# A change to a kernel

A Trainium2 kernel in Tile for eight cores. Each change is traced through the code before it is run; then its result is given, and at the end why.

## The inputs

From the reference program:

~~~python
kernel_name = 'mk_hybrid_d1_jaxref_r8_21788d'
~~~

The reference program's inputs, by name, type and shape, before any split over the cores:

~~~text
L0_attn_a_x: bfloat16 [2, 1024, 256]
L0_attn_a_wq: bfloat16 [256, 256]
L0_attn_a_wk: bfloat16 [256, 64]
L0_attn_a_wv: bfloat16 [256, 64]
L0_attn_a_wo: bfloat16 [256, 256]
L0_attn_b_Wq: bfloat16 [256, 256]
L0_attn_b_bq: bfloat16 [256]
L0_attn_b_Wk: bfloat16 [256, 256]
L0_attn_b_bk: bfloat16 [256]
L0_attn_b_Wv: bfloat16 [256, 256]
L0_attn_b_bv: bfloat16 [256]
L0_attn_b_Wo: bfloat16 [256, 256]
L0_attn_b_bo: bfloat16 [256]
L0_ffn_w_gate_up: bfloat16 [2048, 256]
L0_ffn_w_down: bfloat16 [256, 1024]
~~~

## The kernel

This version passes the check below.

~~~python
from itertools import chain
import ml_dtypes
import numpy as np
import concourse.bass as bass
import concourse.tile as tile
from concourse import mybir
BF = mybir.dt.bfloat16
F32 = mybir.dt.float32
F16 = mybir.dt.float16
ACTF = mybir.ActivationFunctionType
ALU = mybir.AluOpType
AX = mybir.AxisListType
NEG = -1.0e30
PARTS = ((0, 160), (160, 256))
NSUB = (2, 1)
SPLIT = PARTS[0][1] // 32
BANKS = ((tuple(range(5)),), ((0, 1, 2, 7), (3, 4, 5, 6)))
def pieces(part, bank):
    lo, hi = PARTS[part]
    out, off = [], 0
    for j in BANKS[part][bank]:
        q0 = max(lo, 32 * j)
        out.append((j, off, q0 - lo, hi - q0))
        off += hi - q0
    return out, off
def _f16(a):
    return np.ascontiguousarray(a).astype(np.float16)
def _tables():
    freq = 10000.0 ** (-(np.arange(4) * (2.0 / 8)))
    row = np.arange(128) % 32
    d, quad = row // 4, row % 4
    sign = np.where(d % 2 == 0, -1.0, 1.0)
    def tab(pos, is_b):
        ph = pos[None, :] * freq[d // 2][:, None]
        return np.where(is_b[:, None], sign[:, None] * np.sin(ph), np.cos(ph))
    tk = tab(np.arange(1024).astype(np.float64), quad % 2 == 1)
    percore = np.zeros((4, 128, 256))
    mask = np.zeros((4, 128, 288))
    kap = np.arange(128)
    tau = np.arange(128) % 32
    kb = 4 * (kap % 32) + kap // 32
    for i in range(4):
        percore[i] = tab(4.0 * np.arange(256) + i, quad >= 2)
        mask[i, :, 0:128] = np.where(kap[None] <= 4 * tau[:, None] + i, 0, NEG)
        mask[i, :, 128:256] = np.where(kb[None] <= 4 * tau[:, None] + i, 0, NEG)
        mask[i, :, 256:288] = tau[:, None] == np.arange(32)[None]
    return _f16(tk), _f16(percore), mask.astype(ml_dtypes.bfloat16)
def drive(main, *sides):
    for _ in main:
        for side in sides:
            next(side, None)
def drain(gen):
    for _ in gen:
        pass
def input_shard_spec():
    return {"L0_attn_a_x": ("core_a", None, None)}
def kernel(tc, ins, outs):
    _Kernel(tc, ins, outs).run()
class _Kernel:
    def __init__(self, tc, ins, outs):
        self.tc, self.nc, self.ins, self.out = tc, tc.nc, ins, outs[0]
    def run(self):
        tc, nc = self.tc, self.nc
        with (
            tc.sbuf_pool(name="const", bufs=1) as cp,
            tc.sbuf_pool(name="work", bufs=2) as wp,
            tc.psum_pool(name="ps", bufs=1) as pp,
            tc.tile_pool(name="dram", bufs=1, space=bass.MemoryType.DRAM) as dp,
            nc.allow_non_contiguous_dma(reason="small bias loads"),
        ):
            self.cp, self.wp, self.pp, self.dp = cp, wp, pp, dp
            self.loads()
            self.acc = pp.tile([128, 2, 256], F32, name="acc", tag="acc", bufs=1)
            self.nacc = 0
            self.pend = []
            self.done = 0
            self.ybusy = False
            with tc.manual_schedule(engines={mybir.EngineType.PE, mybir.EngineType.DVE, mybir.EngineType.Activation, mybir.EngineType.Pool}):
                self.body()
    def body(self):
        proj = self.project_a()
        next(proj)
        first = chain(self.tail_a(0), self.project_b(0))
        drive(self.attention_a(0), proj, first)
        drain(proj)
        drive(self.attention_a(1), first)
        self.flush()
        second = self.tail_a(1)
        for _ in first:
            next(second)
        drive(self.attention_b(0), second)
        self.flush()
        drain(second)
        first = self.tail_b(0)
        proj = self.project_b(1)
        next(proj)
        drive(self.attention_b(1), proj, first)
        self.flush()
        second = self.tail_b(1)
        for _ in second:
            next(first, None)
        drain(first)
    def loads(self):
        nc, cp, ins = self.nc, self.cp, self.ins
        tk_np, pc_np, mk_np = _tables()
        mk_d = nc.inline_tensor(mk_np, "masks")
        tk_d = nc.inline_tensor(tk_np, "rope_k")
        pc_d = nc.inline_tensor(pc_np, "percore")
        id_d = nc.inline_tensor(_f16(np.eye(128)), "ident")
        idb_d = nc.inline_tensor(np.eye(128).astype(ml_dtypes.bfloat16), "identb")
        self.pid = nc.partition_id()
        self.i = i = self.pid % 4
        self.b = self.pid // 4
        x = ins["L0_attn_a_x"]
        self.x_all = cp.tile([128, 8, 256], BF, name="x_all")
        xv = x[0].rearrange("(j p) d -> p j d", p=128)
        self.w3 = cp.tile([128, 2, 384], BF, name="w3")
        self.xT = cp.tile([128, 2, 1024], BF, name="xT")
        self.tk = cp.tile([128, 1024], F16, name="tk")
        self.pc = cp.tile([128, 256], F16, name="pc")
        self.mk = cp.tile([128, 288], BF, name="mk")
        self.ident = cp.tile([128, 128], F16, name="ident")
        S = SPLIT
        nc.sync.dma_start(out=self.x_all[:, 0:S], in_=xv[:, 0:S])
        for k, (n, a, b) in enumerate((("wk", 256, 320), ("wq", 0, 256), ("wv", 320, 384))):
            nc.scalar.dma_start(out=self.w3[:, :, a:b], in_=ins["L0_attn_a_" + n].rearrange("(c p) n -> p c n", p=128))
        nc.sync.dma_start_transpose(out=self.xT[:, :, 0 : 128 * S], in_=x[0, 0 : 128 * S])
        self.identb = cp.tile([128, 128], BF, name="identb")
        nc.scalar.dma_start(out=self.identb[:], in_=idb_d[:])
        nc.scalar.dma_start(out=self.tk[:], in_=tk_d[:])
        nc.sync.dma_start(out=self.x_all[:, S:8], in_=xv[:, S:8])
        nc.sync.dma_start_transpose(out=self.xT[:, :, 128 * S :], in_=x[0, 128 * S :])
        nc.sync.dma_start(out=self.ident[:], in_=id_d[:])
        nc.gpsimd.dma_start(
            out=self.pc[:], in_=pc_d[bass.ds(i, 1)].rearrange("o p f -> (o p) f")
        )
        nc.gpsimd.dma_start(
            out=self.mk[:], in_=mk_d[bass.ds(i, 1)].rearrange("o p f -> (o p) f")
        )
        self.ones = cp.tile([128, 128], BF, name="ones")
        nc.vector.memset(self.ones[:], 1.0 / 256)
        self.eps = cp.tile([128, 1], F32, name="eps")
        nc.vector.memset(self.eps[:], 1e-5)
        self.half = cp.tile([128, 8], F32, name="half")
        nc.vector.memset(self.half[:], -0.5)
        self.vauga = cp.tile([128, 8, 8, 32], BF, name="vauga")
        nc.vector.memset(self.vauga[:, :, :, 8:32], 1.0)
        warm = self.pp.tile([128, 128], F32, name="warm", tag="s", bufs=3)
        for _ in range(60):
            nc.tensor.matmul(warm[:], self.ones[:], self.ones[:], start=True, stop=True)
        zero = cp.tile([128, 1024], BF, name="zero")
        nc.gpsimd.memset(zero[:], 0.0)
        self.on = [cp.tile([128, 8, 32], F16, name=f"on{k}") for k in range(2)]
        self.bqk = cp.tile([128, 2, 4], BF, name="bqk")
        self.wox = cp.tile([128, 8, 256], BF, name="wox")
        for t in (self.wox, *self.on, self.bqk):
            nc.gpsimd.memset(t[:], 0.0)
        self.x_own = []
        self.x2 = [None, None]
        self.hG = [None, None]
        self.sent = [False, False]
        self.KTb = cp.tile([128, 4, 1024], F16, name="KTb")
        self.QTb = cp.tile([128, 4, 256], F16, name="QTb")
        self.hB = cp.tile([128, 2, 1024], F16, name="hB")
        self.OTb = cp.tile([128, 4, 256], F16, name="OTb")
        self.vaugb = cp.tile([128, 8, 16, 32], BF, name="vaugb")
        self.rs = cp.tile([128, 8], F32, name="rsx")
        wo = ins["L0_attn_a_wo"].rearrange("(L g s d) n -> L g d s n", L=2, g=4, s=4)
        for L in range(2):
            for g in range(4):
                nc.sync.dma_start(out=self.wox[32 * g : 32 * g + 8, 4 * L : 4 * L + 4], in_=wo[L, g])
        self.wgu = cp.tile([128, 2, 2048], BF, name="wgu")
        nc.sync.dma_start_transpose(out=self.wgu[:], in_=ins["L0_ffn_w_gate_up"][:])
        self.wd = cp.tile([128, 8, 256], BF, name="wd")
        nc.sync.dma_start_transpose(out=self.wd[:], in_=ins["L0_ffn_w_down"][:])
        self.wqb, self.wkb = (cp.tile([128, 2, 512], BF, name=n) for n in ("wqb", "wkb"))
        for w, dst in (("Wq", self.wqb), ("Wk", self.wkb)):
            pad = self.dp.tile([16, 32 * 256], BF, name="pad" + w)
            nc.sync.dma_start(out=pad[:].rearrange("h (c f) -> (h c) f", c=8), in_=zero[:, 0:1024])
            nc.sync.dma_start(
                out=pad[:, 0:4096], in_=ins["L0_attn_b_" + w].rearrange("(h d) n -> h (d n)", d=16)
            )
            nc.sync.dma_start_transpose(out=dst[:], in_=pad[:].rearrange("h (d n) -> (h d) n", n=256))
        self.wvb = cp.tile([128, 2, 256], BF, name="wvb")
        nc.sync.dma_start_transpose(out=self.wvb[:], in_=ins["L0_attn_b_Wv"][:])
        pad = self.dp.tile([256, 512], BF, name="padWo")
        nc.sync.dma_start(out=pad[:].rearrange("(p c) f -> p (c f)", p=128), in_=zero[:, 0:1024])
        nc.sync.dma_start(
            out=pad[:].rearrange("n (h r) -> n h r", r=32)[:, :, 0:16],
            in_=ins["L0_attn_b_Wo"].rearrange("n (h d) -> n h d", d=16),
        )
        self.wob = cp.tile([128, 4, 256], BF, name="wob")
        nc.sync.dma_start_transpose(out=self.wob[:], in_=pad[:])
        for k, n in enumerate(("bq", "bk")):
            bv = ins["L0_attn_b_" + n].rearrange("(t g d) -> g d t", t=4, g=4)
            for g in range(4):
                nc.sync.dma_start(out=self.bqk[32 * g : 32 * g + 16, k], in_=bv[g])
        self.bvo = cp.tile([128, 2, 256], BF, name="bvo")
        nc.sync.dma_start(out=self.bvo[:, 0], in_=ins["L0_attn_b_bv"][:].partition_broadcast(128))
        nc.sync.dma_start(out=self.bvo[:, 1], in_=ins["L0_attn_b_bo"][:].partition_broadcast(128))
    def slot(self, shape, dt=F32, name="s"):
        return self.pp.tile(shape, dt, name=name, tag="s", bufs=3)
    def ln_T(self, src, part, tag, dt, dst):
        nc, wp = self.nc, self.wp
        ns = NSUB[part]
        n = (PARTS[part][1] - PARTS[part][0]) // ns
        st = wp.tile([n, ns, 6], F32, name="st" + tag, bufs=1)
        mv = wp.tile([n, ns, 2], F32, name="mv" + tag, bufs=1)
        rs = wp.tile([n, ns], F32, name="rs" + tag, bufs=1)
        h = wp.tile([n, ns, 256], dt, name="h" + tag, bufs=1)
        for k in range(ns):
            nc.vector.bn_stats(st[:, k], src[:, k])
        for k in range(ns):
            nc.vector.bn_aggr(mv[:, k], st[:, k])
        nc.gpsimd.tensor_scalar(rs[:], mv[:, :, 1], 1e-5, None, ALU.add)
        nc.gpsimd.tensor_tensor(rs[:], rs[:], self.half[0:n, 0:ns], ALU.pow)
        yield
        yield
        for k in range(ns):
            nc.vector.tensor_scalar(
                h[:, k], src[:, k], mv[:, k, 0:1], rs[:, k : k + 1], ALU.subtract, ALU.mult
            )
        yield
        ps = self.slot([128, 2, 1024], dt, "tp")
        for k in range(ns):
            for c in range(2):
                nc.tensor.transpose(
                    ps[:, c, n * k : n * k + n], h[:, k, 128 * c : 128 * c + 128], self.ident[0:n, 0:n]
                )
        yield
        nc.vector.tensor_copy(dst[:], ps[:, :, 0 : n * ns])
    def attend(self, part, T, hd, kt, qt, vaug, kv_of, ot, mask, scale):
        banks = BANKS[part]
        for t in range(T):
            half = self.nacc % 2
            self.nacc += 1
            for b in range(len(banks)):
                p = self.scores(part, t, b, kt, qt, mask, scale)
                self.pend.append((part, t, b, p, half, hd, vaug, kv_of, ot, b == len(banks) - 1))
                yield
                if len(self.pend) > 2:
                    self.pv(*self.pend.pop(0))
                yield
    def flush(self):
        while self.pend:
            self.pv(*self.pend.pop(0))
    def scores(self, part, t, b, kt, qt, mask, scale):
        nc, wp = self.nc, self.wp
        lo, hi = PARTS[part]
        pcs, W = pieces(part, b)
        ps = [self.slot([128, 2, 512]) for _ in range(2)]
        for j, off, q0, w in pcs:
            diag = 32 * j >= lo
            for g in range(4 if diag else 0):
                nc.tensor.matmul(
                    ps[g // 2][:, g % 2, off : off + 32],
                    mask[32 * g : 32 * g + 32],
                    self.mk[32 * g : 32 * g + 32, 256:288],
                    start=True,
                    stop=False,
                    skip_group_check=True,
                )
            for g in range(4):
                nc.tensor.matmul(
                    ps[g // 2][:, g % 2, off : off + w],
                    kt(g, t, j),
                    qt[32 * g : 32 * g + 32, t, lo + q0 : hi],
                    start=not diag,
                    stop=True,
                    skip_group_check=True,
                )
        out = []
        for pair in range(2):
            p = wp.tile([128, 2, W], BF, name="p", tag=f"p{part}", bufs=8)
            nc.scalar.activation(p[:], ps[pair][:, :, 0:W], ACTF.Exp, scale=scale)
            out.append(p)
        return out
    def pv(self, part, t, b, p, half, hd, vaug, kv_of, ot, last):
        nc, wp = self.nc, self.wp
        lo, hi = PARTS[part]
        nq = hi - lo
        acc = self.acc[:, half]
        jl = hi // 32 - 1
        pcs, W = pieces(part, b)
        for j, off, q0, w in pcs:
            for g in range(4):
                nc.tensor.matmul(
                    acc[32 * g : 32 * g + 32, q0:nq],
                    vaug[:, j, kv_of(g, t)],
                    p[g // 2][:, g % 2, off : off + w],
                    start=(j == 0),
                    stop=(j == jl),
                    skip_group_check=True,
                )
        if not last:
            return
        nb = nq // 32
        tr = wp.tile([128, nb, 32], F32, name="tr", tag=f"tr{part}")
        nc.vector.transpose(tr[:].rearrange("p a b -> p (a b)"), acc[:, 0:nq])
        rl = wp.tile([128, nb, 1], F32, name="rl", tag=f"rl{part}")
        nc.vector.reciprocal(rl[:], tr[:, :, hd : hd + 1])
        on = self.on[t % 2]
        nc.vector.tensor_tensor(
            on[:, 0:nb, 0:hd], tr[:, :, 0:hd], rl[:].to_broadcast([128, nb, hd]), ALU.mult
        )
        nc.vector.transpose(ot[:, t, lo:hi], on[:, 0:nb].rearrange("p a b -> p (a b)"))
        self.done += 1
    def out_proj(self, part, T, first, ot, w):
        lo, hi = PARTS[part]
        ns = NSUB[part]
        n = (hi - lo) // ns
        y = None
        for t in range(T):
            while self.done <= first + t:
                yield
            yield
            if y is None:
                while self.ybusy:
                    yield
                self.ybusy = True
                y = self.pp.tile([n, ns, 256], F32, name="y", tag="y", bufs=1)
            for a in range(ns):
                self.nc.tensor.matmul(
                    y[:, a],
                    ot[:, t, lo + n * a : lo + n * a + n],
                    w[:, t],
                    start=(t == 0 and a == 0),
                    stop=(t == T - 1),
                    skip_group_check=True,
                )
        return y
    def norm_ffn(self, x, part, dst, tag):
        nc, wp, pp = self.nc, self.wp, self.pp
        ns = NSUB[part]
        nq = PARTS[part][1] - PARTS[part][0]
        n = nq // ns
        hT = wp.tile([128, 2, nq], F16, name="hT" + tag, bufs=1)
        yield from self.ln_T(x, part, tag, F16, hT)
        yield
        hm = wp.tile([128, 8, nq], BF, name="hm" + tag, bufs=1)
        nb = 512 // (2 * nq)
        while self.ybusy:
            yield
        self.ybusy = True
        y = pp.tile([n, ns, 256], F32, name="y", tag="y", bufs=1)
        def down(ms, me):
            for m in range(ms, me):
                for a in range(ns):
                    nc.tensor.matmul(
                        y[:, a],
                        hm[:, m, n * a : n * a + n],
                        self.wd[:, m],
                        start=(m == 0 and a == 0),
                        stop=(m == 7),
                        skip_group_check=True,
                    )
        def gating(ps, sl, m0, th):
            nbk = sl.stop - sl.start
            L = nb * nq
            sg = wp.tile([128, nbk, L], F32, name="sg", tag=f"sg{part}")
            nc.vector.scalar_tensor_tensor(sg[:], th[:], 1.0, ps[:, sl, 0:L], ALU.add, ALU.mult)
            ms = m0 + sl.start * nb
            nc.vector.tensor_tensor(
                hm[:, ms : ms + nbk * nb].rearrange("p (b m) q -> p b (m q)", b=nbk),
                sg[:], ps[:, sl, L : 2 * L], ALU.mult,
            )
            return ms, ms + nbk * nb
        later = []
        for m0 in range(0, 8, 2 * nb):
            ps = self.slot([128, 2, 512], F32, "gu")
            v = ps[:, :, 0 : 2 * nb * nq].rearrange("p b (k m q) -> p b k m q", k=2, m=nb)
            for b in range(2):
                for mm in range(nb):
                    m = m0 + b * nb + mm
                    for k in range(2):
                        for c in range(2):
                            nc.tensor.matmul(
                                v[:, b, k, mm],
                                self.wgu[:, c, 1024 * k + 128 * m : 1024 * k + 128 * m + 128],
                                hT[:, c],
                                start=(c == 0),
                                stop=(c == 1),
                            )
            todo = []
            for sl in [slice(0, 2)] if nb == 1 else [slice(0, 1), slice(1, 2)]:
                th = wp.tile([128, sl.stop - sl.start, nb * nq], F32, name="th", tag=f"th{part}")
                nc.scalar.activation(th[:], ps[:, sl, 0 : nb * nq], ACTF.Tanh, scale=0.5)
                todo.append((ps, sl, m0, th))
            yield
            later += [gating(*q) for q in todo]
            yield
            while len(later) > 1:
                down(*later.pop(0))
        while later:
            down(*later.pop(0))
        yield
        nc.vector.scalar_tensor_tensor(dst[:], y[:], 0.5, x[:], ALU.mult, ALU.add)
        self.ybusy = False
    def project_a(self):
        nc, cp, wp = self.nc, self.cp, self.wp
        x = self.ins["L0_attn_a_x"]
        cm = self.slot([128, 384])
        for c in range(2):
            nc.tensor.matmul(cm[:], self.ones[:], self.w3[:, c], start=(c == 0), stop=(c == 1))
        wck = cp.tile([128, 2, 128], F16, name="wck")
        wcq = cp.tile([128, 2, 256], F16, name="wcq")
        def stats(a, b):
            mv = wp.tile([128, b - a, 2], F32, name="mvx", tag=f"mvx{a}", bufs=1)
            st = wp.tile([128, b - a, 6], F32, name="stx", tag=f"stx{a}", bufs=1)
            for j in range(a, b + 1):
                if j < b:
                    nc.vector.bn_stats(st[:, j - a], self.x_all[:, j])
                if j > a:
                    nc.vector.bn_aggr(mv[:, j - a - 1], st[:, j - a - 1])
            return mv
        rs = self.rs
        tkr = cp.tile([128, 1024], F16, name="tkr")
        pcr = cp.tile([128, 256], F16, name="pcr")
        xTo = cp.tile([128, 2, 256], BF, name="xTo")
        def spread(a, b):
            rh = wp.tile([128, 2, b - a], BF, name="rh", tag=f"rh{a}", bufs=1)
            nc.vector.tensor_copy(rh[:, 0], rs[:, a:b])
            nc.vector.tensor_tensor(rh[:, 1], rs[:, a:b], rh[:, 0], ALU.subtract)
            bc = self.slot([128, 8, 128])
            for j in range(b - a):
                for h in range(2):
                    nc.tensor.matmul(
                        bc[:, j],
                        rh[:, h, j : j + 1].to_broadcast([128, 128]),
                        self.identb[:],
                        start=(h == 0),
                        stop=(h == 1),
                    )
            return bc[:, 0 : b - a].rearrange("p j f -> p (j f)")
        def tables(a, b, bcf):
            nc.vector.tensor_tensor(tkr[:, 128 * a : 128 * b], self.tk[:, 128 * a : 128 * b], bcf, ALU.mult)
            nc.vector.tensor_tensor(
                pcr[:, 32 * a : 32 * b], self.pc[:, 32 * a : 32 * b], self.owned(bcf), ALU.mult
            )
        mv0 = stats(0, SPLIT)
        nc.scalar.activation(rs[:, 0:SPLIT], mv0[:, :, 1], ACTF.Sqrt, bias=self.eps[:])
        nc.vector.reciprocal(rs[:, 0:SPLIT], rs[:, 0:SPLIT])
        bcf = spread(0, SPLIT)
        nc.vector.tensor_tensor(
            wck[:], self.w3[:, :, 256:], cm[:, 256:].unsqueeze(1).to_broadcast([128, 2, 128]), ALU.subtract
        )
        nc.vector.tensor_tensor(
            wcq[:], self.w3[:, :, 0:256], cm[:, 0:256].unsqueeze(1).to_broadcast([128, 2, 256]), ALU.subtract
        )
        tables(0, SPLIT, bcf)
        wkx = cp.tile([128, 2, 2, 4, 8, 4], F16, name="wkx")
        for c in range(2):
            o = wkx[:, c].rearrange("p L g d (r q) -> p (L g d) r q", r=2)
            w = wck[:, c, 0:64]
            nc.scalar.copy(o[:, :, :, 0], w.unsqueeze(2).to_broadcast([128, 64, 2]))
            oe = wkx[:, c].rearrange("p L g (e f) (r q) -> p (L g e) f r q", f=2, r=2)
            we = w.rearrange("p (e f) -> p e f", f=2)
            for f in range(2):
                nc.scalar.copy(oe[:, :, f, :, 1], we[:, :, 1 - f : 2 - f].to_broadcast([128, 32, 2]))
        wqx = cp.tile([128, 2, 2, 4, 4, 8, 4], F16, name="wqx")
        for s in range(4):
            o = wqx[:, :, :, s].rearrange("p c L g d q -> p (c L) g d q")
            w = wcq[:].rearrange("p c (L g s d) -> p (c L) g s d", L=2, g=4, s=4)[:, :, :, s]
            nc.gpsimd.tensor_copy(o[:, :, :, :, 0:2], w.unsqueeze(4).to_broadcast([128, 4, 4, 8, 2]))
            we = w.rearrange("p k g (e f) -> p k g e f", f=2)
            oe = o.rearrange("p k g (e f) q -> p k g e f q", f=2)
            for f in range(2):
                nc.gpsimd.tensor_copy(
                    oe[:, :, :, :, f, 2:4], we[:, :, :, :, 1 - f : 2 - f].to_broadcast([128, 4, 4, 4, 2])
                )
        n0 = PARTS[0][1]
        for c in range(2):
            nc.scalar.copy(xTo[:, c, 0:n0], self.owned(self.xT[:, c, 0 : 4 * n0]))
        KT = self.KTa = cp.tile([128, 2, 1024], F16, name="KTa")
        QT = self.QTa = cp.tile([128, 8, 256], F16, name="QTa")
        self.OTa = cp.tile([128, 8, 256], F16, name="OTa")
        def keys(L):
            ps = self.slot([128, 2, 512], F32, "kps")
            for n in range(2):
                for c in range(2):
                    nc.tensor.matmul(
                        ps[:, n, 0 : 2 * n0],
                        wkx[:, c, L].rearrange("p g d q -> p (g d q)"),
                        self.xT[:, c, 2 * n0 * n : 2 * n0 * n + 2 * n0],
                        start=(c == 0),
                        stop=(c == 1),
                    )
            nc.vector.tensor_tensor(
                KT[:, L, 0 : 4 * n0].rearrange("p (n w) -> p n w", n=2),
                ps[:, :, 0 : 2 * n0],
                tkr[:, 0 : 4 * n0].rearrange("p (n w) -> p n w", n=2),
                ALU.mult,
            )
        def queries(t0, n, part):
            lo, hi = PARTS[part]
            ps = self.slot([128, n, hi - lo], F32, "qps")
            for k in range(n):
                L, s = divmod(t0 + k, 4)
                for c in range(2):
                    nc.tensor.matmul(
                        ps[:, k],
                        wqx[:, c, L, s].rearrange("p g d q -> p (g d q)"),
                        xTo[:, c, lo:hi],
                        start=(c == 0),
                        stop=(c == 1),
                    )
            nc.vector.tensor_tensor(
                QT[:, t0 : t0 + n, lo:hi],
                ps[:],
                pcr[:, lo:hi].unsqueeze(1).to_broadcast([128, n, hi - lo]),
                ALU.mult,
            )
        def values(a, b):
            vps = self.slot([128, 8, 64], F32, "vps")
            for j in range(a, b):
                for c in range(2):
                    nc.tensor.matmul(
                        vps[:, j],
                        self.xT[:, c, 128 * j : 128 * j + 128],
                        wck[:, c, 64:128],
                        start=(c == 0),
                        stop=(c == 1),
                    )
            nc.vector.tensor_tensor(
                self.vauga[:, a:b, :, 0:8],
                vps[:, a:b].rearrange("p j (k d) -> p j k d", d=8),
                rs[:, a:b].unsqueeze(2).unsqueeze(3).to_broadcast([128, b - a, 8, 8]),
                ALU.mult,
            )
        for part, (lo, hi) in enumerate(PARTS):
            ns = NSUB[part]
            n = (hi - lo) // ns
            t = cp.tile([n, ns, 256], BF, name=f"x_own{part}")
            xo = x.rearrange("o (t r) d -> (o r) t d", r=4)
            for a in range(ns):
                nc.gpsimd.dma_start(
                    out=t[:, a],
                    in_=xo[bass.ds(self.i, 1), lo + n * a : lo + n * a + n].rearrange("o t d -> (o t) d"),
                )
            self.x_own.append(t)
        nc.gpsimd.memset(self.vaugb[:, :, :, 16:32], 1.0)
        keys(0)
        queries(0, 2, 0)
        yield
        values(0, SPLIT)
        yield
        queries(2, 2, 0)
        yield
        mv1 = stats(SPLIT, 8)
        yield
        keys(1)
        yield
        queries(4, 2, 0)
        yield
        queries(6, 2, 0)
        yield
        for c in range(2):
            nc.gpsimd.tensor_copy(xTo[:, c, n0:], self.owned(self.xT[:, c, 4 * n0 :]))
        nc.gpsimd.tensor_scalar(rs[:, SPLIT:], mv1[:, :, 1], 1e-5, None, ALU.add)
        nc.gpsimd.tensor_tensor(rs[:, SPLIT:], rs[:, SPLIT:], self.half[:, SPLIT:], ALU.pow)
        yield
        yield
        bcf = spread(SPLIT, 8)
        yield
        tables(SPLIT, 8, bcf)
        yield
        values(SPLIT, 8)
        yield
        ps = self.slot([128, 2, 512], F32, "kps")
        nk = 4 * (256 - n0)
        for L in range(2):
            for c in range(2):
                nc.tensor.matmul(
                    ps[:, L, 0:nk],
                    wkx[:, c, L].rearrange("p g d q -> p (g d q)"),
                    self.xT[:, c, 4 * n0 :],
                    start=(c == 0),
                    stop=(c == 1),
                )
        nc.vector.tensor_tensor(
            KT[:, :, 4 * n0 :], ps[:, :, 0:nk], tkr[:, 4 * n0 :].unsqueeze(1).to_broadcast([128, 2, nk]), ALU.mult
        )
        yield
        queries(0, 4, 1)
        yield
        queries(4, 4, 1)
    def owned(self, ap):
        return ap.rearrange("p (t r) -> p t r", r=4)[:, :, bass.ds(self.i, 1)].rearrange("p t o -> p (t o)")
    def attention_a(self, part):
        KT = self.KTa
        return self.attend(
            part, 8, 8,
            lambda g, t, j: KT[32 * g : 32 * g + 32, t // 4, 128 * j : 128 * j + 128],
            self.QTa, self.vauga, lambda g, t: 4 * (t // 4) + g, self.OTa,
            self.mk[:, 0:128], 8 ** -0.5,
        )
    def tail_a(self, part):
        nc, cp, wp = self.nc, self.cp, self.wp
        lo, hi = PARTS[part]
        nq, ns = hi - lo, NSUB[part]
        n = nq // ns
        y = yield from self.out_proj(part, 8, 8 * part, self.OTa, self.wox)
        x1 = cp.tile([n, ns, 256], F32, name=f"x1_{part}")
        nc.vector.tensor_tensor(x1[:], y[:], self.x_own[part][:], ALU.add)
        self.ybusy = False
        x2 = self.x2[part] = cp.tile([n, ns, 256], F32, name=f"x2_{part}")
        yield from self.norm_ffn(x1, part, x2, f"f1{part}")
        hT3 = cp.tile([128, 2, nq], F16, name=f"hT3_{part}")
        yield from self.ln_T(x2, part, f"l3{part}", F16, hT3)
        hG = cp.tile([128, 8, 2 * nq], F16, name=f"hG{part}")
        self.bcast(hG, hT3[:].rearrange("p c f -> p (c f)"), f"h{part}")
        self.hG[part] = hG
        self.sent[part] = True
        QT = self.QTb
        for t2 in range(2):
            ps = self.slot([128, 2, 512], F32, "qb")
            for k in range(2):
                t = 2 * t2 + k
                for c in range(2):
                    nc.tensor.matmul(
                        ps[:, k, 0:nq],
                        self.wqb[:, c, 128 * t : 128 * t + 128],
                        hT3[:, c],
                        start=(c == 0),
                        stop=(c == 1),
                    )
            nc.vector.tensor_tensor(
                QT[:, 2 * t2 : 2 * t2 + 2, lo:hi],
                ps[:, :, 0:nq],
                self.bqk[:, 0, 2 * t2 : 2 * t2 + 2].unsqueeze(2).to_broadcast([128, 2, nq]),
                ALU.add,
            )
    def project_b(self, part):
        nc = self.nc
        lo, hi = PARTS[part]
        for _ in range(5 if part == 0 else 0):
            yield
        hG, KT, hB = self.hG[part], self.KTb, self.hB
        j0, j1 = lo // 32, hi // 32
        src = hG[:, bass.ds(self.b * 4, 4)].rearrange("p r (c j f) -> p r c j f", c=2, f=32)
        for c in range(2):
            nc.vector.tensor_copy(
                hB[:, c, 128 * j0 : 128 * j1].rearrange("p (j r f) -> p j r f", r=4, f=32),
                src[:, :, c].rearrange("p r j f -> p j r f"),
            )
        nk = 128 * (j1 - j0)
        w = nk // 2 if nk > 512 else nk
        def keys(t):
            ps = self.slot([128, 2, 512], F32, "kb")
            for m in range(nk // w):
                for c in range(2):
                    nc.tensor.matmul(
                        ps[:, m, 0:w],
                        self.wkb[:, c, 128 * t : 128 * t + 128],
                        hB[:, c, 128 * j0 + w * m : 128 * j0 + w * m + w],
                        start=(c == 0),
                        stop=(c == 1),
                    )
            o = KT[:, t, 128 * j0 : 128 * j1].rearrange("p (m w) -> p m w", w=w)
            if t % 2 == 0:
                nc.scalar.activation(o, ps[:, 0 : nk // w, 0:w], ACTF.Identity, bias=self.bqk[:, 1, t : t + 1])
            else:
                nc.vector.tensor_scalar(o, ps[:, 0 : nk // w, 0:w], self.bqk[:, 1, t : t + 1], None, ALU.add)
        def values(a, b):
            ps = self.slot([128, 4, 256], F32, "vb")
            for j in range(a, b):
                for c in range(2):
                    nc.tensor.matmul(
                        ps[:, j - a],
                        hB[:, c, 128 * j : 128 * j + 128],
                        self.wvb[:, c],
                        start=(c == 0),
                        stop=(c == 1),
                    )
            nc.vector.tensor_tensor(
                self.vaugb[:, a:b, :, 0:16],
                ps[:, 0 : b - a].rearrange("p k (h d) -> p k h d", d=16),
                self.bvo[:, 0].rearrange("p (h d) -> p h d", d=16).unsqueeze(1).to_broadcast([128, b - a, 16, 16]),
                ALU.add,
            )
        keys(0)
        yield
        if part == 0:
            values(0, 3)
            yield
            values(3, 5)
        else:
            values(5, 8)
        for t in range(1, 4):
            yield
            keys(t)
    def bcast(self, every, mine, stream):
        n = mine.shape[0]
        with self.tc.collective(
            replica_groups=[list(range(8))], shared_outs=[every[:]], sems=1, stream=stream
        ) as cc:
            (recv,) = cc.sems
            cc.remote_dma_broadcast_einops(every[:], mine, remote_sem=recv, repeat="R p f -> S p R f")
            cc.wait_inc(recv, 16, acquire=[every[:]])
    def attention_b(self, part):
        KT = self.KTb
        return self.attend(
            part, 4, 16,
            lambda g, t, j: KT[32 * g : 32 * g + 32, t, 128 * j : 128 * j + 128],
            self.QTb, self.vaugb, lambda g, t: 4 * t + g, self.OTb,
            self.mk[:, 128:256], 0.25,
        )
    def tail_b(self, part):
        nc, cp = self.nc, self.cp
        lo, hi = PARTS[part]
        nq, ns = hi - lo, NSUB[part]
        n = nq // ns
        y = yield from self.out_proj(part, 4, 16 + 4 * part, self.OTb, self.wob)
        x2b = cp.tile([n, ns, 256], F32, name=f"x2b{part}")
        nc.gpsimd.tensor_tensor(
            x2b[:], self.x2[part][:], self.bvo[0:n, 1].unsqueeze(1).to_broadcast([n, ns, 256]), ALU.add
        )
        x3 = cp.tile([n, ns, 256], F32, name=f"x3_{part}")
        nc.vector.tensor_tensor(x3[:], y[:], x2b[:], ALU.add)
        self.ybusy = False
        xo = cp.tile([n, ns, 256], BF, name=f"xo{part}")
        yield from self.norm_ffn(x3, part, xo, f"f2{part}")
        G = cp.tile([n, 8, ns * 256], BF, name=f"G{part}")
        self.bcast(G, xo[:].rearrange("p a d -> p (a d)"), f"o{part}")
        ov = self.out[:, 4 * lo : 4 * hi].rearrange("b (a p i) d -> b a p i d", a=ns, i=4)
        Gv = G[:].rearrange("p (b i) (a d) -> p b a i d", b=2, a=ns)
        for b in range(2):
            for a in range(ns):
                (nc.sync, nc.scalar)[(a + b) % 2 if ns == 1 else a].dma_start(out=ov[b, a], in_=Gv[:, b, a])
~~~

## The check

Each version is built for the chip and then run in the instruction-level simulator with its race detector on. The run must end, and the outputs must be finite and agree with the reference within bounds. A version can fail by a data race, a semaphore race, a deadlock, NaN or inf, wrong values, a read of memory that it has not written, or a refusal by the build. The simulator fills memory that was never written with NaN and refuses most reads of bytes that still belong to an earlier tile. Tile gives a tile its slot at its first write; tiles of one tag take their slots in the order in which the code first writes them, while other ready work may be reordered; a deadlock over slots is found when the kernel is built.

## Change 1, to the kernel above

~~~diff
--- before.py
+++ after.py
@@ -45,13 +45,19 @@
         mask[i, :, 128:256] = np.where(kb[None] <= 4 * tau[:, None] + i, 0, NEG)
         mask[i, :, 256:288] = tau[:, None] == np.arange(32)[None]
     return _f16(tk), _f16(percore), mask.astype(ml_dtypes.bfloat16)
-def drive(main, *sides):
-    for _ in main:
-        for side in sides:
-            next(side, None)
-def drain(gen):
-    for _ in gen:
-        pass
+TICK = (850, 610)
+class Side:
+    def __init__(self, gen):
+        self.gen, self.wake, self.over = gen, 0, False
+    def step(self, now):
+        if not self.over and now >= self.wake:
+            try:
+                self.wake = now + (next(self.gen) or 0)
+            except StopIteration:
+                self.over = True
+    def drain(self):
+        while not self.over:
+            self.step(self.wake)
 def input_shard_spec():
     return {"L0_attn_a_x": ("core_a", None, None)}
 def kernel(tc, ins, outs):
@@ -73,33 +79,44 @@
             self.acc = pp.tile([128, 2, 256], F32, name="acc", tag="acc", bufs=1)
             self.nacc = 0
             self.pend = []
-            self.done = 0
+            self.held = False
             self.ybusy = False
             with tc.manual_schedule(engines={mybir.EngineType.PE, mybir.EngineType.DVE, mybir.EngineType.Activation, mybir.EngineType.Pool}):
                 self.body()
+    def drive(self, main, part, *sides):
+        for _ in main:
+            self.now += TICK[part]
+            for side in sides:
+                side.step(self.now)
+    def together(self, *sides):
+        while not all(q.over for q in sides):
+            self.now += 100
+            for q in sides:
+                q.step(self.now)
     def body(self):
-        proj = self.project_a()
-        next(proj)
-        first = chain(self.tail_a(0), self.project_b(0))
-        drive(self.attention_a(0), proj, first)
-        drain(proj)
-        drive(self.attention_a(1), first)
+        self.now = 0
+        self.done_at = []
+        proj = Side(self.project_a())
+        proj.step(0)
+        first = Side(chain(self.tail_a(0), self.project_b(0)))
+        self.drive(self.attention_a(0), 0, proj, first)
+        proj.drain()
+        self.drive(self.attention_a(1), 1, first)
         self.flush()
-        second = self.tail_a(1)
-        for _ in first:
-            next(second)
-        drive(self.attention_b(0), second)
+        second = Side(self.tail_a(1))
+        while not first.over:
+            first.step(self.now)
+            second.step(self.now)
+            self.now += 200
+        self.drive(self.attention_b(0), 0, second)
         self.flush()
-        drain(second)
-        first = self.tail_b(0)
-        proj = self.project_b(1)
-        next(proj)
-        drive(self.attention_b(1), proj, first)
+        second.drain()
+        first = Side(self.tail_b(0))
+        proj = Side(self.project_b(1))
+        proj.step(self.now)
+        self.drive(self.attention_b(1), 1, proj, first)
         self.flush()
-        second = self.tail_b(1)
-        for _ in second:
-            next(first, None)
-        drain(first)
+        self.together(first, Side(self.tail_b(1)))
     def loads(self):
         nc, cp, ins = self.nc, self.cp, self.ins
         tk_np, pc_np, mk_np = _tables()
@@ -214,21 +231,21 @@
             nc.vector.bn_aggr(mv[:, k], st[:, k])
         nc.gpsimd.tensor_scalar(rs[:], mv[:, :, 1], 1e-5, None, ALU.add)
         nc.gpsimd.tensor_tensor(rs[:], rs[:], self.half[0:n, 0:ns], ALU.pow)
-        yield
-        yield
+        yield 900 + 1200 * ns // 2 + 700
         for k in range(ns):
             nc.vector.tensor_scalar(
                 h[:, k], src[:, k], mv[:, k, 0:1], rs[:, k : k + 1], ALU.subtract, ALU.mult
             )
-        yield
+        yield 350 * ns + 100
         ps = self.slot([128, 2, 1024], dt, "tp")
         for k in range(ns):
             for c in range(2):
                 nc.tensor.transpose(
                     ps[:, c, n * k : n * k + n], h[:, k, 128 * c : 128 * c + 128], self.ident[0:n, 0:n]
                 )
-        yield
+        yield 500
         nc.vector.tensor_copy(dst[:], ps[:, :, 0 : n * ns])
+        yield 500
     def attend(self, part, T, hd, kt, qt, vaug, kv_of, ot, mask, scale):
         banks = BANKS[part]
         for t in range(T):
@@ -249,26 +266,27 @@
         lo, hi = PARTS[part]
         pcs, W = pieces(part, b)
         ps = [self.slot([128, 2, 512]) for _ in range(2)]
-        for j, off, q0, w in pcs:
-            diag = 32 * j >= lo
-            for g in range(4 if diag else 0):
-                nc.tensor.matmul(
-                    ps[g // 2][:, g % 2, off : off + 32],
-                    mask[32 * g : 32 * g + 32],
-                    self.mk[32 * g : 32 * g + 32, 256:288],
-                    start=True,
-                    stop=False,
-                    skip_group_check=True,
-                )
-            for g in range(4):
-                nc.tensor.matmul(
-                    ps[g // 2][:, g % 2, off : off + w],
-                    kt(g, t, j),
-                    qt[32 * g : 32 * g + 32, t, lo + q0 : hi],
-                    start=not diag,
-                    stop=True,
-                    skip_group_check=True,
-                )
+        for heads in ((0, 1), (2, 3)) if self.held else ((0, 1, 2, 3),):
+            for j, off, q0, w in pcs:
+                diag = 32 * j >= lo
+                for g in heads if diag else ():
+                    nc.tensor.matmul(
+                        ps[g // 2][:, g % 2, off : off + 32],
+                        mask[32 * g : 32 * g + 32],
+                        self.mk[32 * g : 32 * g + 32, 256:288],
+                        start=True,
+                        stop=False,
+                        skip_group_check=True,
+                    )
+                for g in heads:
+                    nc.tensor.matmul(
+                        ps[g // 2][:, g % 2, off : off + w],
+                        kt(g, t, j),
+                        qt[32 * g : 32 * g + 32, t, lo + q0 : hi],
+                        start=not diag,
+                        stop=True,
+                        skip_group_check=True,
+                    )
         out = []
         for pair in range(2):
             p = wp.tile([128, 2, W], BF, name="p", tag=f"p{part}", bufs=8)
@@ -304,19 +322,20 @@
             on[:, 0:nb, 0:hd], tr[:, :, 0:hd], rl[:].to_broadcast([128, nb, hd]), ALU.mult
         )
         nc.vector.transpose(ot[:, t, lo:hi], on[:, 0:nb].rearrange("p a b -> p (a b)"))
-        self.done += 1
+        self.done_at.append(self.now)
     def out_proj(self, part, T, first, ot, w):
         lo, hi = PARTS[part]
         ns = NSUB[part]
         n = (hi - lo) // ns
         y = None
         for t in range(T):
-            while self.done <= first + t:
-                yield
-            yield
+            while len(self.done_at) <= first + t:
+                yield 0
+            if self.now < self.done_at[first + t] + 1900:
+                yield self.done_at[first + t] + 1900 - self.now
             if y is None:
                 while self.ybusy:
-                    yield
+                    yield 0
                 self.ybusy = True
                 y = self.pp.tile([n, ns, 256], F32, name="y", tag="y", bufs=1)
             for a in range(ns):
@@ -336,12 +355,11 @@
         n = nq // ns
         hT = wp.tile([128, 2, nq], F16, name="hT" + tag, bufs=1)
         yield from self.ln_T(x, part, tag, F16, hT)
-        yield
         hm = wp.tile([128, 8, nq], BF, name="hm" + tag, bufs=1)
         nb = 512 // (2 * nq)
-        while self.ybusy:
-            yield
-        self.ybusy = True
+        while self.ybusy or self.held:
+            yield 0
+        self.ybusy = self.held = True
         y = pp.tile([n, ns, 256], F32, name="y", tag="y", bufs=1)
         def down(ms, me):
             for m in range(ms, me):
@@ -354,46 +372,42 @@
                         stop=(m == 7),
                         skip_group_check=True,
                     )
-        def gating(ps, sl, m0, th):
-            nbk = sl.stop - sl.start
-            L = nb * nq
-            sg = wp.tile([128, nbk, L], F32, name="sg", tag=f"sg{part}")
-            nc.vector.scalar_tensor_tensor(sg[:], th[:], 1.0, ps[:, sl, 0:L], ALU.add, ALU.mult)
-            ms = m0 + sl.start * nb
+        ps = self.slot([128, 2, 512], F32, "gu")
+        L = nb * nq
+        def gate_up(st):
+            v = ps[:, st % 2, 0 : 2 * L].rearrange("p (k m q) -> p k m q", k=2, m=nb)
+            for mm in range(nb):
+                m = nb * st + mm
+                for k in range(2):
+                    for c in range(2):
+                        nc.tensor.matmul(
+                            v[:, k, mm],
+                            self.wgu[:, c, 1024 * k + 128 * m : 1024 * k + 128 * m + 128],
+                            hT[:, c],
+                            start=(c == 0),
+                            stop=(c == 1),
+                        )
+            th = wp.tile([128, L], F32, name="th", tag=f"th{part}")
+            nc.scalar.activation(th[:], ps[:, st % 2, 0:L], ACTF.Tanh, scale=0.5)
+            return th
+        def gating(st, th):
+            sg = wp.tile([128, L], F32, name="sg", tag=f"sg{part}")
+            nc.vector.scalar_tensor_tensor(sg[:], th[:], 1.0, ps[:, st % 2, 0:L], ALU.add, ALU.mult)
             nc.vector.tensor_tensor(
-                hm[:, ms : ms + nbk * nb].rearrange("p (b m) q -> p b (m q)", b=nbk),
-                sg[:], ps[:, sl, L : 2 * L], ALU.mult,
-            )
-            return ms, ms + nbk * nb
-        later = []
-        for m0 in range(0, 8, 2 * nb):
-            ps = self.slot([128, 2, 512], F32, "gu")
-            v = ps[:, :, 0 : 2 * nb * nq].rearrange("p b (k m q) -> p b k m q", k=2, m=nb)
-            for b in range(2):
-                for mm in range(nb):
-                    m = m0 + b * nb + mm
-                    for k in range(2):
-                        for c in range(2):
-                            nc.tensor.matmul(
-                                v[:, b, k, mm],
-                                self.wgu[:, c, 1024 * k + 128 * m : 1024 * k + 128 * m + 128],
-                                hT[:, c],
-                                start=(c == 0),
-                                stop=(c == 1),
-                            )
-            todo = []
-            for sl in [slice(0, 2)] if nb == 1 else [slice(0, 1), slice(1, 2)]:
-                th = wp.tile([128, sl.stop - sl.start, nb * nq], F32, name="th", tag=f"th{part}")
-                nc.scalar.activation(th[:], ps[:, sl, 0 : nb * nq], ACTF.Tanh, scale=0.5)
-                todo.append((ps, sl, m0, th))
-            yield
-            later += [gating(*q) for q in todo]
-            yield
-            while len(later) > 1:
-                down(*later.pop(0))
-        while later:
-            down(*later.pop(0))
-        yield
+                hm[:, nb * st : nb * st + nb].rearrange("p m q -> p (m q)"), sg[:], ps[:, st % 2, L : 2 * L], ALU.mult
+            )
+        NS = 8 // nb
+        ths = {}
+        for st in range(NS + 2):
+            if st < NS:
+                ths[st] = gate_up(st)
+            if 0 <= st - 1 < NS:
+                gating(st - 1, ths.pop(st - 1))
+            if st == NS:
+                self.held = False
+            if st >= 2:
+                down(nb * (st - 2), nb * (st - 1))
+            yield 500
         nc.vector.scalar_tensor_tensor(dst[:], y[:], 0.5, x[:], ALU.mult, ALU.add)
         self.ybusy = False
     def project_a(self):
@@ -558,8 +572,7 @@
             nc.gpsimd.tensor_copy(xTo[:, c, n0:], self.owned(self.xT[:, c, 4 * n0 :]))
         nc.gpsimd.tensor_scalar(rs[:, SPLIT:], mv1[:, :, 1], 1e-5, None, ALU.add)
         nc.gpsimd.tensor_tensor(rs[:, SPLIT:], rs[:, SPLIT:], self.half[:, SPLIT:], ALU.pow)
-        yield
-        yield
+        yield 1500
         bcf = spread(SPLIT, 8)
         yield
         tables(SPLIT, 8, bcf)
@@ -633,8 +646,7 @@
     def project_b(self, part):
         nc = self.nc
         lo, hi = PARTS[part]
-        for _ in range(5 if part == 0 else 0):
-            yield
+        yield 3800 if part == 0 else 0
         hG, KT, hB = self.hG[part], self.KTb, self.hB
         j0, j1 = lo // 32, hi // 32
         src = hG[:, bass.ds(self.b * 4, 4)].rearrange("p r (c j f) -> p r c j f", c=2, f=32)
~~~

### Trace

1. The diff, hunk by hunk.
- `drive`/`drain` become class `Side`, with a wake time, and `TICK = (850, 610)`.
- `run`/`body`: `self.done` becomes the list `done_at`; `held` and `now` are added; the sides are stepped by time; `together` replaces the last loop.
- `ln_T`: yields carry times and one more follows the copy. The `tp` slot (tag `s`, 3 buffers) is the same.
- `scores`: matmul order splits into head pairs when `held`.
- `pv`/`out_proj`: `done_at.append(self.now)`, and a wait of 1900.
- `norm_ffn`: one `gu` slot for the whole FFN, with bank `st % 2` per stage; `th` and `sg` are now `[128, L]`; a `held` lock is added.
- `project_a`: two yields become `yield 1500`.
- `project_b`: the loop of 5 or 0 yields becomes `yield 3800 if part == 0 else 0`.

2. `Side`. Does `step` handle a bare yield? `next(self.gen) or 0` turns None into 0. `drain` calls `self.step(self.wake)`, which always satisfies `now >= self.wake`, so each turn advances the generator. It leaves `kernel.now` frozen. `out_proj` tests `self.now` with `if`, not `while`, so one yield passes it. `body` drains `proj` (project_a, no lock) and `second` after `first` is over, so no other holder of `ybusy` or `held` exists. The Python loops end.

3. `done_at` indices. attention_a(0) appends 8 entries (0–7), attention_a(1) 8 (8–15, only on `last`), attention_b(0) 4 (16–19), attention_b(1) 4 (20–23). The calls use first = 0, 8, 16 and 20. The counts agree, and `flush` precedes the loops that need every entry. `while not first.over` adds 200 per trip and `together` 100, so every wake time is reached.

4. The FFN stages. For part 0, nq = 160, nb = 512 // 320 = 1, L = 160, NS = 8. For part 1, nq = 96, nb = 2, L = 192, NS = 4. A stage fills 2L = 320 or 384 fp32 of a 512-element bank.
- First trip, st = 0: `gate_up(0)` writes bank 0 and Tanh reads it.
- st = 1: `gate_up(1)` writes bank 1; `gating(0)` reads bank 0.
- Middle trip, st = 4: `gate_up(4)` writes bank 0, whose last reader `gating(2)` was emitted at st = 3; then `gating(3)` and `down` of stage 2.
- Last trip, st = NS + 1: only `down` of stage NS − 1, whose `hm` was written at st = NS by `gating(NS - 1)`.

All m from 0 to 7 are covered, with `start` at m = 0, a = 0 and `stop` at m = 7. Can the second `start=(c == 0)` in a bank spoil a group? The Trainium skill's PSUM page says the first matmul's flag clears bits over the bank, not data. Each group is finished (c = 0, 1) before the next begins, so the sums survive. Each VectorE instruction in `gating` has one PSUM input (`th` and `sg` are SBUF), as that page requires.

5. Slots of tag `s`. `gu` holds one of three from its first write to `gating(NS - 1)`, and the `held` lock admits one FFN at a time. Could `scores` with its two tiles starve? If another side keeps a `tp` tile across a yield, one slot is left. In that state `held` is true, so heads (0, 1) finish `ps[0]` before heads (2, 3) first write `ps[1]`. Exp of `ps[0]` depends only on the first pair, and it frees the slot. `held = False` is set after `gating(NS - 1)` is emitted, so later unsplit scores wait only on work that precedes them in the code. No cycle is found.

6. Does splitting the heads alter accumulation? In one bank (a head g) the order is still mask matmul with `start`, then the key matmul for that j, then the next j. The groups stay sequential per bank, so the sums do not change.

7. `project_b` and its first step. The removed text was `for _ in range(5 if part == 0 else 0): yield`. For part 1 that yields zero times, so the old `next(proj)` ran through the `hB` copies and `keys(0)` to the yield after it. The new text parses as `yield (3800 if part == 0 else 0)`. For part 1 it yields the value 0, but it does yield. What does `proj.step(self.now)` then emit? wake = 0, so one `next` runs, and it stops at that yield. Nothing is emitted: no `hB` copy, no `keys(0)`.

8. Following that into `self.drive(self.attention_b(1), 1, proj, first)`. `for _ in main` advances attention first: t = 0, b = 0, `self.scores(1, 0, 0, ...)`. `BANKS[1][0]` is (0, 1, 2, 7). For j = 7, `kt(g, 0, 7)` is `KT[32g:32g+32, 0, 896:1024]`. Who has written it? `project_b(0)` has lo = 0, hi = 160, so j0 = 0, j1 = 5, and it writes `KT[:, t, 0:640]`. The writer of columns 640:1024 is `project_b(1)` (j0 = 5, j1 = 8), emitted only when `side.step` runs after the first attention yield. `KTb` gets no memset in `loads`; the memset list is `self.wox, *self.on, self.bqk`, besides separate ones on other tiles.

9. Could the scheduler put `keys(0)` ahead? Dependencies follow program order. The read in `scores` is emitted before the write, so the write becomes a later write that must wait for the read. The engines are also under `manual_schedule`. The read therefore happens first on every schedule, without a race. `KTb` sits in pool `const` with one buffer and its own tag, so these bytes belong to no earlier tile; they are unwritten and hold NaN.

10. Later pieces. After the first yield `proj` emits `keys(0)`; after the second, `values(5, 8)`; after the third, `keys(1)`. So t = 0, b = 1 (j = 3 to 6) and t = 1 onwards find their keys. The first pv of part 1 is emitted with the third scores entry, after the values. Only the j = 7 block of t = 0 is exposed, for all four g.

11. `project_b(0)` under the same change: it waits 3800 after `tail_a(0)`, and `while not first.over` completes it before attention_b(0) starts. Its keys are therefore in place.

12. Weighing. The FFN rewrite, slot locks and time loops close. The extra yield in `project_b(1)` leaves `KTb[:, 0, 896:1024]` unwritten when the first scores of attention_b(1) read it, on every schedule. The forecast is a read of never-written memory; the NaN it would carry into Exp and the output is the next sign, and the nearest alternative label.

Verdict before the run: it reads memory that it has not written, or goes out of bounds (chance of passing: 4 in 100).

### Result

The version read memory that it had not written, or went out of bounds.

~~~text
concourse.bass_interp.WorkerFailure: Worker process crashed during simulation: 1 (exit code 1), 2 (exit code 1), 3 (exit code 1), 4 (exit code 1), 5 (exit code 1), 6 (exit code 1), 7 (exit code 1), 8 (exit code 1)
Worker 1 raised RuntimeError: Attempt to read data for sbuf tensor KTb_211 (id: 23) accessed memory that's uninitialized
(The other workers' errors are in this exception's `raised`, and on stderr.)
~~~

## Trying a fix

Steps 7 to 9 found it: `proj.step(self.now)` stops at the added `yield` before `keys(0)`, so `KTb_211`, the tile `KTb`, is read at `[:, 0, 896:1024]` while uninitialized. `project_b(1)` must reach `keys(0)` on its first step; only part 0 may yield 3800.

~~~diff
--- before.py
+++ after.py
@@ -647,5 +647,6 @@
         nc = self.nc
         lo, hi = PARTS[part]
-        yield 3800 if part == 0 else 0
+        if part == 0:
+            yield 3800
         hG, KT, hB = self.hG[part], self.KTb, self.hB
         j0, j1 = lo // 32, hi // 32
~~~

`proj.step(self.now)` now emits the `hB` copies and `keys(0)` before the first part 1 scores. `values(5, 8)` follows the first attention yield and `keys(1)` the second, before their readers at the first `pv` and t = 1. `hG[1]` exists after `second.drain()`. The remaining risk is a slot deadlock or a race in the reordered FFN; with one `gu`, one possible `tp` and split heads, three slots suffice, so a pass is likely. Chance of passing: 91 in 100.

The patched version passed the check.

The run confirms that the early `keys(0)` write clears the stop; the patched version was not run on a chip. It cures the fault and gives up no part of the change, since part 0 keeps its 3800. "must reach `keys(0)` on its first step" is too strict: a second `proj.step(self.now)` before `drive` would also emit it. The forecast's slot argument met no deadlock, but no hunk was tested alone.

## Why change 1 failed

The rule comes from the code: a generator suspends at a yield whatever value it carries, and what follows is emitted only on a later step. Before the change, `range(5 if part == 0 else 0)` gave part 1 no yield, so `next(proj)` emitted the key write ahead of the first scores. A chip would be harmed too: by the code's order, leftover SBUF bytes would serve as keys for t = 0, unmasked where causal (not run).

The trace in hindsight. Step 7 decided it, and step 8 followed it to the columns; both hold. Step 10's recount holds for the failing version: `keys(0)` comes after the first attention yield, `values(5, 8)` after the second, `keys(1)` after the third. The patched version's pass in the simulator supports the closures of steps 2 to 6 (time loops, stage banks, the `held` lock, split heads) there. The message does not name the columns; these rest on the code.

To carry over. When an edit puts a yield on a path that had none, as when a loop of yields that may run zero times becomes one yield with a conditional value, check whether that path now suspends, and which writes the caller's first step was relied on to emit before the next reader.
